# Second-layer tail: lifting h' out of PSUM before the divide, and a new schedule of tail steps inside the next batch's first layer

A Trainium2 kernel in raw Bass, reviewed for correctness before it was run.

## The reference

~~~python
import numpy as np
import jax
import jax.numpy as jnp
def _softmax(x, axis=-1):
    return jax.nn.softmax(x, axis=axis)
def _gelu(x):
    return jax.nn.gelu(x, approximate=True)
def _silu(x):
    return jax.nn.silu(x)
def _sigmoid(x):
    return jax.nn.sigmoid(x)
def _layernorm(x, axis=-1, eps=1e-05):
    m = jnp.mean(x, axis=axis, keepdims=True)
    v = jnp.var(x, axis=axis, keepdims=True)
    return (x - m) / jnp.sqrt(v + eps)
def _scatter_add(tgt, idx, src, axis=0):
    return tgt.at[idx].add(src)
def _segment_sum(src, seg, n):
    return jax.ops.segment_sum(src, seg, n)
kernel_name = 'mk_adj_resnorm_d2_adj_r2_87d675'
def setup_inputs(seed: int=0):
    np.random.seed(seed)
    _w = jnp.asarray
    def _rec_inputs():
        import jax
        import jax.numpy as jnp
        _gk = jax.random.key(seed)
        x = -0.0005207 + 1.001 * jax.random.normal(jax.random.fold_in(_gk, 1), (8, 1024, 128), jnp.float32)
        _a = jax.random.bernoulli(jax.random.fold_in(_gk, 2), 0.0078125, (1024, 1024))
        _a = jnp.logical_or(_a, jnp.swapaxes(_a, -1, -2))
        _a = jnp.logical_or(_a, jnp.eye(1024, dtype=bool))
        adj = _a.astype(jnp.int32)
        return (x, adj)
    x, adj = _rec_inputs()
    def _L0_gnn_setup():
        import jax, jax.numpy as jnp
        import numpy as np
        import math
        CHUNK = 128
        NUM_HEADS = 4
        EPS = 1e-05
        key = jax.random.key(seed)
        ks = jax.random.split(key, 12)
        B, N, F = (4, 1024, 128)
        x = jax.random.normal(ks[0], (B, N, F), dtype=jnp.float32)
        adj_matrix = jax.random.randint(ks[1], (N, N), 0, 2, dtype=jnp.int32)
        s = 1.0 / math.sqrt(F)
        Wq = jax.random.normal(ks[2], (F, F), dtype=jnp.float32) * s
        bq = jnp.zeros((F,), dtype=jnp.float32)
        Wk = jax.random.normal(ks[3], (F, F), dtype=jnp.float32) * s
        bk = jnp.zeros((F,), dtype=jnp.float32)
        Wv = jax.random.normal(ks[4], (F, F), dtype=jnp.float32) * s
        bv = jnp.zeros((F,), dtype=jnp.float32)
        Wo = jax.random.normal(ks[5], (F, F), dtype=jnp.float32) * s
        bo = jnp.zeros((F,), dtype=jnp.float32)
        gamma = jnp.ones((F,), dtype=jnp.float32)
        beta = jnp.zeros((F,), dtype=jnp.float32)
        return {'x': x, 'adj_matrix': adj_matrix, 'Wq': Wq, 'bq': bq, 'Wk': Wk, 'bk': bk, 'Wv': Wv, 'bv': bv, 'Wo': Wo, 'bo': bo, 'gamma': gamma, 'beta': beta}
    _L0_gnn_all = _L0_gnn_setup()
    _L0_gnn_in = {k: v for k, v in _L0_gnn_all.items() if k in ('Wq', 'bq', 'Wk', 'bk', 'Wv', 'bv', 'Wo', 'bo', 'gamma', 'beta')}
    del _L0_gnn_all
    def _L1_gnn_setup():
        import jax, jax.numpy as jnp
        import numpy as np
        ALPHA = 0.2
        key = jax.random.key(seed)
        k1, k2, k3, k4 = jax.random.split(key, 4)
        B, N, Din, Dout = (8, 1024, 128, 128)
        h = jax.random.normal(k1, (B, N, Din), dtype=jnp.float32)
        adj = jax.random.randint(k2, (N, N), 0, 2, dtype=jnp.int32)
        w_bound = float(np.sqrt(6.0 / (Din + Dout)))
        a_bound = float(np.sqrt(6.0 / (2 * Dout + 1)))
        W = jax.random.uniform(k3, (Din, Dout), dtype=jnp.float32, minval=-w_bound, maxval=w_bound)
        a = jax.random.uniform(k4, (2 * Dout, 1), dtype=jnp.float32, minval=-a_bound, maxval=a_bound)
        return {'h': h, 'adj': adj, 'W': W, 'a': a}
    _L1_gnn_all = _L1_gnn_setup()
    _L1_gnn_in = {k: v for k, v in _L1_gnn_all.items() if k in ('W', 'a')}
    del _L1_gnn_all
    return {'x': x, 'adj': adj, 'L0_gnn_Wq': _L0_gnn_in['Wq'], 'L0_gnn_bq': _L0_gnn_in['bq'], 'L0_gnn_Wk': _L0_gnn_in['Wk'], 'L0_gnn_bk': _L0_gnn_in['bk'], 'L0_gnn_Wv': _L0_gnn_in['Wv'], 'L0_gnn_bv': _L0_gnn_in['bv'], 'L0_gnn_Wo': _L0_gnn_in['Wo'], 'L0_gnn_bo': _L0_gnn_in['bo'], 'L0_gnn_gamma': _L0_gnn_in['gamma'], 'L0_gnn_beta': _L0_gnn_in['beta'], 'L1_gnn_W': _L1_gnn_in['W'], 'L1_gnn_a': _L1_gnn_in['a']}
def reference(x, adj, L0_gnn_Wq, L0_gnn_bq, L0_gnn_Wk, L0_gnn_bk, L0_gnn_Wv, L0_gnn_bv, L0_gnn_Wo, L0_gnn_bo, L0_gnn_gamma, L0_gnn_beta, L1_gnn_W, L1_gnn_a):
    import jax
    import jax.numpy as jnp
    def _L0_gnn_ref(x, adj_matrix, Wq, bq, Wk, bk, Wv, bv, Wo, bo, gamma, beta):
        import jax, jax.numpy as jnp
        import numpy as np
        import math
        CHUNK = 128
        NUM_HEADS = 4
        EPS = 1e-05
        B, N, Fin = x.shape
        H = NUM_HEADS
        Dout = Wq.shape[0]
        Dh = Dout // H
        Nc = N // CHUNK
        q = (x @ Wq.T + bq).reshape(B, N, H, Dh).transpose(0, 2, 1, 3)
        k = (x @ Wk.T + bk).reshape(B, N, H, Dh).transpose(0, 2, 1, 3)
        v = (x @ Wv.T + bv).reshape(B, N, H, Dh).transpose(0, 2, 1, 3)
        kc = k.reshape(B, H, Nc, CHUNK, Dh)
        vc = v.reshape(B, H, Nc, CHUNK, Dh)
        scores = jnp.einsum('bhnd,bhjcd->bhnjc', q, kc) / jnp.sqrt(jnp.asarray(Dh, dtype=q.dtype))
        scores = jnp.clip(scores, -10.0, 10.0)
        mask = adj_matrix.reshape(N, Nc, CHUNK)[None, None]
        scores = jnp.where(mask == 0, jnp.asarray(-10.0, scores.dtype), scores)
        attn = jax.nn.softmax(scores, axis=-1)
        ctx = jnp.einsum('bhnjc,bhjcd->bhnd', attn, vc)
        ctx = ctx.transpose(0, 2, 1, 3).reshape(B, N, Dout)
        out = ctx @ Wo.T + bo
        out = out + x
        mu = jnp.mean(out, axis=-1, keepdims=True)
        var = jnp.mean(jnp.square(out - mu), axis=-1, keepdims=True)
        out = (out - mu) * jax.lax.rsqrt(var + EPS) * gamma + beta
        return out
    def _L1_gnn_ref(h, adj, W, a):
        import jax, jax.numpy as jnp
        import numpy as np
        ALPHA = 0.2
        Wh = jnp.matmul(h, W)
        D = W.shape[1]
        e_src = jnp.matmul(Wh, a[:D])
        e_dst = jnp.matmul(Wh, a[D:])
        e = e_src + jnp.swapaxes(e_dst, 1, 2)
        e = jnp.where(e > 0, e, ALPHA * e)
        mask = (adj > 0)[None, :, :]
        e = jnp.where(mask, e, -jnp.inf)
        alpha_w = jax.nn.softmax(e, axis=-1)
        h_prime = jnp.matmul(alpha_w, Wh)
        return jax.nn.elu(h_prime)
    x = _layernorm(x + _L0_gnn_ref(x, adj, L0_gnn_Wq, L0_gnn_bq, L0_gnn_Wk, L0_gnn_bk, L0_gnn_Wv, L0_gnn_bv, L0_gnn_Wo, L0_gnn_bo, L0_gnn_gamma, L0_gnn_beta), axis=-1)
    x = _layernorm(x + _L1_gnn_ref(x, adj, L1_gnn_W, L1_gnn_a), axis=-1)
    return x
_drawn_inputs = setup_inputs
def setup_inputs(seed=0):
    import zlib
    import numpy as np
    out = dict(_drawn_inputs(seed))
    spreads = {'L0_gnn_bq': (0.0, 0.389),
     'L0_gnn_bk': (0.0, 2.0),
     'L0_gnn_bv': (0.0, 0.1),
     'L0_gnn_bo': (0.0, 0.269),
     'L0_gnn_gamma': (1.0, 0.2),
     'L0_gnn_beta': (0.0, 0.1)}
    factors = {}
    for name, (base, spread) in spreads.items():
        noise = np.random.default_rng([zlib.crc32(name.encode()), seed]).standard_normal(out[name].shape)
        drawn = base * np.exp(spread * noise) if base else spread * noise
        out[name] = jnp.asarray(drawn.astype(out[name].dtype))
    for name, factor in factors.items():
        out[name] = (out[name] * factor).astype(out[name].dtype)
    return out
~~~

## The kernel before

This version passed the check below.

Parts that the change does not touch are left out, as marked.

~~~python
import math
from contextlib import ExitStack
import numpy as np
import concourse.bass as bass
from concourse import mybir
F32 = mybir.dt.float32
F32R = mybir.dt.float32r
BF16 = mybir.dt.bfloat16
U8 = mybir.dt.uint8
I32 = mybir.dt.int32
ALU = mybir.AluOpType
ACT = mybir.ActivationFunctionType
AX = mybir.AxisListType
P = 128
HEADS = 4
SCORE_CLIP = 10.0
NEG_SLOPE = 0.2
LN_EPS = 1e-5
TINY = 1e-30
NEG_BIG = -1e30
def build(nc, x, adj, Wq, bq, Wk, bk, Wv, bv, Wo, bo, gamma, beta, W1, a1, out):
    B, N, F = x.shape
    assert F == P and N % P == 0
    NT = N // P
    DH = F // HEADS
    HALF = 512
    NH = N // HALF
    Q = 4
    NQ = N // Q
    assert NT * Q == DH and NT == 8
    SCALE = 1.0 / math.sqrt(DH)
    LO = float(np.exp(np.float32(-SCORE_CLIP)))
    HI = float(np.exp(np.float32(SCORE_CLIP)))
    E_SLOTS = 3
    LAG = 2
    P_SLOTS = 2 * HEADS
    SEL_ROWS = NT * Q * P // N
    EARLY = 4
    CUT = 6
    GROUPS = ((0, 1), (2, 3), (4, 5), (6, 7))
    with ExitStack() as ctx:
        def sb(name, shape, dt=F32):
            return ctx.enter_context(nc.sbuf_tensor(name, shape, dt))
        def sem(name):
            return ctx.enter_context(nc.semaphore(name))
# ... lines 46 to 84 left out
        m_tmp = sb("m_tmp", [P, NT])
        den = sb("den", [P, NT])
        shift_col = m_tmp
        q_hi = u_sb[:, 0, :].bitcast(F32R)
        q_lo = u_sb[:, 1, :].bitcast(F32R)
        k_hi = u_sb[:, 2, :].bitcast(F32R)
        k_lo = u_sb[:, 3, :].bitcast(F32R)
        adj_i = [(u_sb if t < 4 else p_sb)[:, 4 + t % 4, :].bitcast(I32) for t in range(NT)]
        adj_bf = [[p_sb[:, 2 * n + m, 0:N // 2].bitcast(BF16) for m in range(2)] for n in range(2)]
        sel_flat = clip_t[:, 0:SEL_ROWS, :]
# ... lines 95 to 104 left out
        h_exp = u_sb[:, 5, :]
        h1 = u_sb[:, 6, :]
        den_sb = u_sb[:, 7, :]
        z1 = u_sb[:, 7, :]
        out_sb = u_sb[:, 7, :]
        ps = [ctx.enter_context(nc.psum_tensor(f"ps{n}", [P, N], F32)) for n in range(2)]
        ps_u = ctx.enter_context(nc.psum_tensor("ps_u", [P, N], F32))
        ps_rest = ctx.enter_context(nc.psum_tensor("ps_rest", [P, N], F32))
# ... lines 113 to 138 left out
        k_ps = sem("k_ps")
        v_ps = sem("v_ps")
        hi_ready = sem("hi_ready")
        lo_ready = sem("lo_ready")
        v_ready = sem("v_ready")
        q_stacked = sem("q_stacked")
        k_stacked = [sem(f"k_stacked{h}") for h in range(HEADS)]
        scores_ready = sem("scores_ready")
        exp_ready = sem("exp_ready")
        probs_ready = sem("probs_ready")
        u_ready = sem("u_ready")
        u_saved = sem("u_saved")
        sums_done = sem("sums_done")
        r_chain = sem("r_chain")
        r_split = sem("r_split")
        r_ps = sem("r_ps")
        u_scaled = sem("u_scaled")
        added = sem("added")
        o_ps = sem("o_ps")
        xb_ready = sem("xb_ready")
        var_ready = sem("var_ready")
        rstd_ready = sem("rstd_ready")
        act_chain = sem("act_chain")
        dve_chain = sem("dve_chain")
        shift_ready = sem("shift_ready")
        x1_ready = sem("x1_ready")
        x1_more = sem("x1_more")
        x1T_ps = sem("x1T_ps")
        x1T_ready = sem("x1T_ready")
        wh_ps = sem("wh_ps")
        drow_ps = sem("drow_ps")
        sd_ps = sem("sd_ps")
        wh_ready = sem("wh_ready")
        m_ready = sem("m_ready")
        mrow_ps = sem("mrow_ps")
        slope_ready = sem("slope_ready")
        shifted = sem("shifted")
        exp1_ready = sem("exp1_ready")
        probs1_ready = sem("probs1_ready")
        h_ps = sem("h_ps")
        hT_ready = sem("hT_ready")
        den_ready = sem("den_ready")
        den_ps = sem("den_ps")
        hp_ps = sem("hp_ps")
        den_inv = sem("den_inv")
        h1_ready = sem("h1_ready")
        elu_exp = sem("elu_exp")
        out_ready = sem("out_ready")
        out_stored = sem("out_stored")
        ADDS = sum(len(g) - 1 for g in GROUPS) + 1
        DVE_CHAIN = 22
        ACT_CHAIN = 4
        def adds_before(j):
            return sum(1 for g in GROUPS for c in g[1:] if c < j)
        TAIL_PE = {4: "turn", 6: "den"}
        TAIL_ACT = {3: "save", 7: "divide", 9: "elu", 19: "rstd"}
        TAIL_DVE = {3: "den", 6: "inverse", 9: "residual", 11: "elu", 13: "stats0", 15: "stats1",
                    17: "variance", 21: "out0", 23: "out1"}
        HELD = {6: (6,), 8: (7, 8, 9)}
        DVE_KEEPS = (0, 2, 4, 6)
        MAX_TILES = (range(0, 6), range(6, NT))
        block = ctx.enter_context(nc.Block())
        @block.sync
        def _(sp):
            sp.dma_start(x_sb[:], x[0].rearrange("(t p) f -> p t f", p=P)).then_inc(x_loaded, 16)
            for n, w in enumerate((Wq, Wk, Wv, Wo, W1)):
                sp.dma_start(w_nat[n], w).then_inc(w_loaded, 16)
            sp.dma_start(a_sb[:, 0:1], a1[0:P, :]).then_inc(b_loaded, 16)
            sp.dma_start(a_sb[:, 1:2], a1[P:2 * P, :]).then_inc(out_stored, 16)
            for t in range(NT):
                sp.dma_start(adj_i[t], adj[t * P:(t + 1) * P, :]).then_inc(adj_loaded[t], 16)
            def stack(i):
                def copies(st, src, quad, h, done):
                    sp.dma_start(st[quad * DH:(quad + 1) * DH, h, :].bitcast(F32),
                                 src[h * DH:(h + 1) * DH, :].bitcast(F32)).then_inc(done, 16)
                for src, quads, done in ((q_hi, (0, 2), hi_ready), (q_lo, (1, 3), lo_ready)):
                    sp.wait_ge(done, i * 2 + 1)
                    for quad in quads:
                        for h in range(HEADS):
                            copies(q_st, src, quad, h, q_stacked)
                sp.wait_ge(hi_ready, i * 2 + 2)
                sp.wait_ge(lo_ready, i * 2 + 2)
                for h in range(HEADS):
                    for quad in range(4):
                        copies(k_st, k_hi if quad < 2 else k_lo, quad, h, k_stacked[h])
            def batch(i, last):
                if not last:
                    sp.wait_ge(xb_ready, i * 2 + 2)
                    sp.dma_start(x_sb[:], x[bass.ds(i + 1, 1)].rearrange("a (t p) f -> p (a t) f", p=P)
                                 ).then_inc(x_loaded, 16)
                    stack(i + 1)
                sp.wait_ge(out_ready, i + 1)
                sp.dma_start(out[bass.ds(i, 1)].rearrange("a (t p) f -> p (a t) f", p=P),
                             out_sb.rearrange("p (t f) -> p t f", f=F)).then_inc(out_stored, 16)
            stack(0)
            with sp.Fori(0, B - 1) as i:
                batch(i, False)
            batch(B - 1, True)
            sp.wait_ge(out_stored, 16 * B + 16)
        @block.gpsimd
        def _(pool):
            pool.memset(ident[:], 0.0).then_inc(memsets, 1)
            pool.memset(ident_bf[:], 0.0).then_inc(memsets, 1)
# ... lines 242 to 271 left out
        def _(act):
# ... lines 273 to 278 left out
            act.wait_ge(wT_ps, 1)
            act.activation(w_t[:, 0:4, :].rearrange("p a f -> p (a f)"), ps_u[:, 0:4 * F], ACT.Copy
                           ).then_inc(wT_ready, 1)
            act.activation(w_t[:, 4, :], ps_u[:, 4 * F:5 * F], ACT.Copy).then_inc(wT_ready, 1)
            def rstd_of(i, k, step):
                act.wait_ge(var_ready, i * 3 + k + 1)
# ... lines 285 to 288 left out
            def save_xT(i):
                act.wait_ge(xT_ps, i + 1)
                act.activation(xT[:], ps[0][:], ACT.Copy).then_inc(xT_ready, 1)
            def high_parts(i):
                act.wait_ge(q_ps, i + 1)
# ... lines 294 to 296 left out
            def save_v(i):
                act.wait_ge(v_ps, i + 1)
                act.activation(v_sb[:].rearrange("p t f -> p (t f)"), ps_u[:], ACT.Copy
                               ).then_inc(v_ready, 1)
            def first_layer(i, tail):
                def save_u(j, half):
                    act.wait_ge(u_ready, i * NT * NH + j * NH + half + 1)
                    if half == 0:
                        if j == 5 and tail:
                            act.wait_ge(out_ready, i)
                        elif j == NT - 1:
                            act.wait_ge(out_stored, i * 16 + 16)
                    act.activation(u_sb[:, j, half * HALF:(half + 1) * HALF],
                                   ps_u[:, half * HALF:(half + 1) * HALF], ACT.Copy).then_inc(u_saved, 1)
                for g in range(NT * HEADS):
                    act.wait_ge(scores_ready, i * NT * HEADS + g + 1)
                    if g >= E_SLOTS:
                        act.wait_ge(probs_ready, i * NT * HEADS + g - E_SLOTS + 1)
                    elif tail:
                        act.wait_ge(probs1_ready, i * NT - (NT - 1 - g) % E_SLOTS)
                    act.activation(e_sb[:, g % E_SLOTS, :], ps[g % 2][:], ACT.Exp, scale=SCALE
                                   ).then_inc(exp_ready, 1)
                    if tail and g in TAIL_ACT:
                        second_end(i - 1, TAIL_ACT[g])
                    j, half = divmod(g - 2 * HEADS - LAG + 1, HEADS)
                    if j >= 0 and half < NH:
                        save_u(j, half)
                saved = max(0, NT * HEADS - 2 * HEADS - LAG + 1)
                for j in range(NT):
                    for half in range(NH):
                        if j * HEADS + half >= saved:
                            save_u(j, half)
            def layers(i, last):
                if not last:
                    save_xT(i + 1)
                rstd_of(i, 0, 1)
                if not last:
                    high_parts(i + 1)
                    save_v(i + 1)
                rstd_of(i, 1, 2)
                act.wait_ge(shift_ready, i + 1)
                for t in range(NT // 2, NT):
                    ins = act.activation(x1[:, t, :], z0[:, t * P:(t + 1) * P], ACT.Identity,
                                         bias=shift_col[:, t:t + 1], scale=rstd_col[:, t:t + 1])
                ins.then_inc(x1_more, 1)
                for half in range(NH):
                    s = slice(half * HALF, (half + 1) * HALF)
                    act.wait_ge(x1T_ps, i * 2 + half + 1)
                    act.activation(x1T[:, s], ps_u[:, s], ACT.Copy).then_inc(x1T_ready, 1)
                act.wait_ge(wh_ps, i + 1)
                act.activation(wh, ps[1][:], ACT.Copy).then_inc(wh_ready, 1)
                def exp1(t):
                    act.wait_ge(shifted, i * NT + t + 1)
                    act.activation(e_sb[:, t % E_SLOTS, :], e_sb[:, t % E_SLOTS, :], ACT.Exp
                                   ).then_inc(exp1_ready, 1)
                for t in range(NT):
                    if t >= E_SLOTS:
                        act.wait_ge(probs1_ready, i * NT + t - E_SLOTS + 1)
                    for n, which in enumerate(((0, HALF), (HALF, N)) if t == 0 else ((0, N),)):
                        s = slice(*which)
                        if t == 0:
                            act.wait_ge(mrow_ps, i * 3 + n + 1)
                        ins = act.activation(e_sb[:, t % E_SLOTS, s], ps[0][:, s], ACT.Identity,
                                             bias=d_slope[:, t:t + 1])
                    ins.then_inc(slope_ready, 1)
                    if t:
                        exp1(t - 1)
                exp1(NT - 1)
            def second_end(i, step):
                if step == "save":
                    act.wait_ge(h_ps, i * 2 + 2)
                    act.activation(hT, ps_u[:], ACT.Copy).then_inc(hT_ready, 1)
                elif step == "divide":
                    act.wait_ge(hp_ps, i + 1)
                    act.wait_ge(den_inv, i + 1)
                    for t in range(NT):
                        ins = act.activation(h1[:, t * P:(t + 1) * P], ps_u[:, t * P:(t + 1) * P],
                                             ACT.Identity, scale=den[:, t:t + 1])
                    ins.then_inc(h1_ready, 1)
                elif step == "elu":
                    act.wait_ge(h1_ready, i + 1)
                    act.activation(h_exp, h1, ACT.Relu, scale=-1.0).then_inc(act_chain, 1)
                    act.wait_ge(act_chain, i * ACT_CHAIN + 3)
                    act.activation(h_exp, h_exp, ACT.Exp, scale=-1.0).then_inc(elu_exp, 1)
                elif step == "rstd":
                    rstd_of(i, 2, 4)
            save_xT(0)
            act.wait_ge(consts, 5 + HEADS)
            act.activation(sel[:].rearrange("p k m -> p (k m)"),
                           sel_flat.rearrange("p a c -> p (a c)"), ACT.Copy).then_inc(sel_ready, 1)
            act.wait_ge(b_loaded, 7 * 16)
            high_parts(0)
            save_v(0)
            act.wait_ge(sel_ready, 1)
            for t in range(NT):
                q = slice(t * P, (t + 1) * P)
                for m, dst, bias, scale in ((0, clip_t, lo_col[:], HI), (1, keep_t, 0.0, 255.0)):
                    if m and t in DVE_KEEPS:
                        continue
                    act.wait_ge(adj_ps, 2 * t + m + 1)
                    act.activation(dst[:, :, q], adj_t(m, t).rearrange("p (c q) -> p c q", q=P),
                                   ACT.Identity, bias=bias, scale=scale
                                   ).then_inc(keep_act if m else clip_made, 1)
            first_layer(0, False)
            with act.Fori(0, B - 1) as i:
                layers(i, False)
                first_layer(i + 1, True)
            layers(B - 1, True)
            for step in TAIL_ACT.values():
                second_end(B - 1, step)
        @block.tensor
        def _(pe):
            pe.wait_ge(ident_ready, 2)
            pe.wait_ge(w_loaded, 5 * 16)
            for n in range(5):
                mm = pe.transpose(ps_u[:, n * F:(n + 1) * F], w_nat[n], ident[:])
            mm.then_inc(wT_ps, 1)
            def turn_x(i):
                pe.wait_ge(x_loaded, i * 16 + 16)
                for t in range(NT):
                    mm = pe.transpose(ps[0][:, t * P:(t + 1) * P], x_sb[:, t, :], ident[:])
                mm.then_inc(xT_ps, 1)
            def queries_keys(i):
                if isinstance(i, int) and i == 0:
                    pe.wait_ge(wT_ready, 2)
                pe.wait_ge(xT_ready, i + 1)
                for n, (dst, done) in enumerate(((ps[1], q_ps), (ps[0], k_ps))):
                    for half in range(NH):
                        s = slice(half * HALF, (half + 1) * HALF)
                        mm = pe.matmul(dst[:, s], w_t[:, n, :], xT[:, s], start=True, stop=True)
                    mm.then_inc(done, 1)
            def values(i):
                for t in range(NT):
                    mm = pe.matmul(ps_u[:, t * P:(t + 1) * P], xT[:, t * P:(t + 1) * P], w_t[:, 2, :],
                                   start=True, stop=True)
                mm.then_inc(v_ps, 1)
            def scores(i, j, h, tail):
                g = j * HEADS + h
                if g == 0:
                    if tail:
                        pe.wait_ge(slope_ready, i * NT)
                    else:
                        pe.wait_ge(lo_ready, i * 2 + 2)
                    pe.wait_ge(q_stacked, i * 4 * HEADS * 16 + 4 * HEADS * 16)
                elif g == 1:
                    if tail:
                        pe.wait_ge(shifted, i * NT)
                else:
                    pe.wait_ge(exp_ready, i * NT * HEADS + g - 1)
                if j == 0:
                    pe.wait_ge(k_stacked[h], i * 4 * 16 + 4 * 16)
                for half in range(NH):
                    s = slice(half * HALF, (half + 1) * HALF)
                    mm = pe.matmul(ps[g % 2][:, s], k_st[:, h, j * P:(j + 1) * P], q_st[:, h, s],
                                   start=True, stop=True)
                mm.then_inc(scores_ready, 1)
            def first_layer(i, tail):
                def probs(j, h):
                    return p_sb[:, (j * HEADS + h) % P_SLOTS, :]
                def times_v(j, half):
                    if j:
                        pe.wait_ge(u_saved, i * NT * NH + (j - 1) * NH + half + 1)
                    elif half == 0:
                        pe.wait_ge(v_ready, i + 1)
                        if tail:
                            pe.wait_ge(h1_ready, i)
                    s = slice(half * HALF, (half + 1) * HALF)
                    for h in range(HEADS):
                        d = slice(h * DH, (h + 1) * DH)
                        mm = pe.matmul(ps_u[d, s], v_sb[:, j, d], probs(j, h)[:, s], start=True, stop=True)
                    mm.then_inc(u_ready, 1)
                def sums(j, quarters):
                    if quarters[0] == 0:
                        pe.wait_ge(probs_ready, i * NT * HEADS + (j + 1) * HEADS)
                    for c in quarters:
                        k = j * Q + c
                        for h in range(HEADS):
                            mm = pe.matmul(chunk_sums[j >= CUT][h * DH:(h + 1) * DH, :],
                                           one_hot[:, DH - 1 - k:2 * DH - 1 - k],
                                           probs(j, h)[:, c * NQ:(c + 1) * NQ],
                                           start=(k in (0, CUT * Q)), stop=(k in (CUT * Q - 1, NT * Q - 1)),
                                           skip_group_check=True)
                    if k in (CUT * Q - 1, NT * Q - 1):
                        mm.then_inc(sums_done, 1)
                for g in range(EARLY if tail else 0, NT * HEADS + HEADS + LAG, 2):
                    if g < NT * HEADS:
                        for n in (g, g + 1):
                            scores(i, n // HEADS, n % HEADS, tail)
                    if tail and g in TAIL_PE:
                        second_end(i - 1, TAIL_PE[g])
                    for n in (HELD.get(g) if tail and g in HELD else (g, g + 1)):
                        j, piece = divmod(n - HEADS - LAG, HEADS)
                        if j == NT - 1 and piece % 2 == 0:
                            if piece == 0:
                                pe.wait_ge(r_split, i * 2 + 1)
                                pe.wait_ge(exp_ready, (i + 1) * NT * HEADS)
                                for k in range(3):
                                    inverse_sums(i, k)
                            else:
                                inverse_sums(i, 3)
                        if j >= 0 and piece < 2:
                            sums(j, (2 * piece, 2 * piece + 1))
                        elif j >= 0:
                            times_v(j, piece - 2)
            def inverse_sums(i, j):
                if j == 0:
                    pe.wait_ge(sel_ready, 1)
                if j == CUT:
                    pe.wait_ge(r_split, i * 2 + 2)
                if j >= 2:
                    pe.wait_ge(u_scaled, i * NT + j - 1)
                for c in range(Q):
                    for n in range(2):
                        mm = pe.matmul(ps[j % 2][:, c * NQ:(c + 1) * NQ], sel[:, j * Q + c, :],
                                       r_part[:, int(j >= CUT), n, :], start=(n == 0), stop=(n == 1))
                mm.then_inc(r_ps, 1)
            def layers(i, last):
                def project(n, half):
                    j = GROUPS[n][-1]
                    final = n == len(GROUPS) - 1
                    if half == 0 and n == 0:
                        pe.wait_ge(u_saved, (i + 1) * NT * NH)
                    if half == 0 or final:
                        pe.wait_ge(added, i * ADDS + adds_before(j + 1) + (half if final else 0))
                    for t in range(half * NT // 2, (half + 1) * NT // 2):
                        mm = pe.matmul(ps_u[:, t * P:(t + 1) * P], parts[n][:, t * P:(t + 1) * P],
                                       w_t[:, 3, :], start=(n == 0 and t == half * NT // 2),
                                       stop=final, skip_group_check=True)
                    if final:
# ... lines 526 to 540 left out
                for half in range(NH):
                    pe.wait_ge((x1_ready, x1_more)[half], i + 1)
                    for t in range(half * NT // 2, (half + 1) * NT // 2):
                        mm = pe.transpose(ps_u[:, t * P:(t + 1) * P], x1[:, t, :], ident[:])
                    mm.then_inc(x1T_ps, 1)
                pe.wait_ge(wa_ready, 1)
# ... lines 547 to 579 left out
                for t in range(NT):
                    if t >= NT - 3 and not last:
                        scores(i + 1, 0, t - NT + 3, True)
                    pe.wait_ge(probs1_ready, i * NT + t + 1)
                    for half in range(NH):
                        s = slice(half * HALF, (half + 1) * HALF)
                        pe.matmul(ps_u[:, s], wh[:, t * P:(t + 1) * P], p_sb[:, t, s],
                                  start=(t == 0), stop=(t == NT - 1), skip_group_check=True)
                    if t == 3:
# ... lines 589 to 593 left out
            def second_end(i, step):
                if step == "den":
                    pe.wait_ge(den_ready, i * 2 + 2)
                    for t in range(NT):
                        mm = pe.matmul(ps_small[:, t:t + 1], den_sb[:, t * P:(t + 1) * P], quad_first[:],
                                       start=True, stop=True)
                    mm.then_inc(den_ps, 1)
                elif step == "turn":
                    pe.wait_ge(hT_ready, i + 1)
                    for t in range(NT):
                        mm = pe.transpose(ps_u[:, t * P:(t + 1) * P], hT[:, t * P:(t + 1) * P], ident[:])
                    mm.then_inc(hp_ps, 1)
            def turn_adj(t):
                pe.wait_ge(adj_cmp, 3 * t + 2)
                for m in range(2):
                    if t:
                        if m == 0:
                            pe.wait_ge(clip_made, t)
                        else:
                            made = [n for n in range(t) if (n in DVE_KEEPS) == (t - 1 in DVE_KEEPS)]
                            pe.wait_ge(keep_dve if t - 1 in DVE_KEEPS else keep_act, len(made))
                    for c in range(NT):
                        mm = pe.transpose(adj_t(m, t)[:, c * P:(c + 1) * P],
# ... lines 617 to 637 left out
            layers(B - 1, True)
            for step in TAIL_PE.values():
                second_end(B - 1, step)
        @block.vector
        def _(dve):
# ... lines 643 to 650 left out
            HALF_TILES = (range(0, NT // 2), range(NT // 2, NT))
            def invert(i, part):
                steps = [i * 6 + part * 3]
                def chain(ins):
                    steps[0] = steps[0] + 1
                    ins.then_inc(r_chain, 1)
                    dve.wait_ge(r_chain, steps[0])
                dve.wait_ge(sums_done, i * 2 + part + 1)
# ... lines 659 to 663 left out
            def first_layer(i, end):
                for g in range(NT * HEADS):
                    j = g // HEADS
                    if g == (CUT + 1) * HEADS:
                        invert(i, 0)
                    if g % HEADS == 0:
                        if j >= 2:
                            dve.wait_ge(u_ready, i * NT * NH + (j - 1) * NH)
                        elif end:
                            dve.wait_ge(h_ps, i * 2 - 1 + j)
                    dve.wait_ge(exp_ready, i * NT * HEADS + g + 1)
                    dve.scalar_tensor_tensor(out=p_sb[:, g % P_SLOTS, :], in0=e_sb[:, g % E_SLOTS, :],
                                             scalar=LO, in1=clip_t[:, j, :], op0=ALU.max,
                                             op1=ALU.min).then_inc(probs_ready, 1)
                    if end and g in TAIL_DVE:
                        end(TAIL_DVE[g])
            def layers(i, last):
                steps = [0]
                def mark(ins):
                    steps[0] += 1
                    ins.then_inc(dve_chain, 1)
                    return steps[0]
                def need(step):
                    dve.wait_ge(dve_chain, i * DVE_CHAIN + step)
                def chain(ins):
                    need(mark(ins))
                def take_stats(src, which):
                    for t in which:
                        ins = dve.bn_stats(stats[:, t, :], src[:, t, :])
                    return ins
                def variance():
                    dve.tensor_tensor(halves[:, 0, :], stats[:, :, 1], stats[:, :, 4], ALU.add)
                    step = mark(dve.tensor_tensor(halves[:, 1, :], stats[:, :, 1], stats[:, :, 4],
# ... lines 697 to 704 left out
                def normalise(src, dst, which):
                    for t in which:
                        ins = dve.tensor_scalar(dst[:, t, :], src[:, t, :], mean[:, t:t + 1],
                                                rstd_col[:, t:t + 1], ALU.subtract, ALU.mult)
                    return ins
                starts = {g[0]: n for n, g in enumerate(GROUPS)}
                group_of = {j: n for n, g in enumerate(GROUPS) for j in g}
                def add(j):
                    n = group_of[j]
                    dve.wait_ge(u_scaled, i * NT + j + 1)
                    if j - 1 not in starts:
                        dve.wait_ge(added, i * ADDS + adds_before(j))
                    for s in (slice(0, N),) if j < NT - 1 else (slice(0, HALF), slice(HALF, N)):
                        dve.tensor_tensor(parts[n][:, s], parts[n][:, s], u_sb[:, j, s], ALU.add
                                          ).then_inc(added, 1)
                for j in range(NT):
# ... lines 721 to 723 left out
                    dve.wait_ge(r_ps, i * NT + j + 1)
                    dst = parts[starts[j]] if j in starts else u_sb[:, j, :]
                    dve.tensor_tensor(dst, u_sb[:, j, :], ps[j % 2][:], ALU.mult).then_inc(u_scaled, 1)
                    if j and j - 1 not in starts:
                        add(j - 1)
                add(NT - 1)
                dve.wait_ge(xb_ready, i * 2 + 2)
                for half in range(NH):
                    s = slice(half * HALF, (half + 1) * HALF)
                    dve.wait_ge(o_ps, i * 2 + half + 1)
                    step = mark(dve.tensor_tensor(y0[:, s], ps_u[:, s], xb[:, s], ALU.add))
                    if half:
                        take_stats(tiles(y0), HALF_TILES[0])
                    else:
                        first = step
                        need(first)
                need(step)
                chain(take_stats(tiles(y0), HALF_TILES[1]))
                variance()
                for t in range(NT):
                    ins = dve.scalar_tensor_tensor(out=tiles(g0)[:, t, :], in0=tiles(y0)[:, t, :],
                                                   scalar=mean[:, t:t + 1], in1=rows[:, 1, :],
                                                   op0=ALU.subtract, op1=ALU.mult)
                chain(ins)
                dve.wait_ge(rstd_ready, i * 3 + 1)
                done = []
                for which in HALF_TILES:
                    for t in which:
                        ins = dve.scalar_tensor_tensor(out=tiles(z0)[:, t, :], in0=tiles(g0)[:, t, :],
                                                       scalar=rstd_col[:, t:t + 1],
                                                       in1=tiles(x_beta)[:, t, :],
                                                       op0=ALU.mult, op1=ALU.add)
                    done.append(mark(ins))
                need(done[0])
                take_stats(tiles(z0), HALF_TILES[0])
                need(done[1])
                chain(take_stats(tiles(z0), HALF_TILES[1]))
                variance()
                dve.wait_ge(rstd_ready, i * 3 + 2)
                dve.scalar_tensor_tensor(out=shift_col[:], in0=mean[:], scalar=-1.0, in1=rstd_col[:],
# ... lines 764 to 769 left out
                for half, which in enumerate(MAX_TILES):
                    w = slice(which[0], which[-1] + 1)
                    for t in which:
                        ins = dve.tensor_tensor_reduce(p_sb[:, t, :], ps_rest[:], bias_n[:, t, :], 1.0,
                                                       NEG_BIG, ALU.add, ALU.max, row_max[:, t:t + 1])
                    if half == 0:
                        dve.wait_ge(sd_ps, i + 1)
                        ins = dve.tensor_copy(sd_col[:].rearrange("p t c -> p (t c)"), ps[0][:, 0:2 * NT])
                    chain(ins)
                    step = mark(dve.tensor_tensor(m_tmp[:, w], row_max[:, w], sd_col[:, w, 0], ALU.add))
                    dve.tensor_scalar(d_slope[:, w], sd_col[:, w, 1], NEG_SLOPE, None, ALU.mult)
# ... lines 781 to 801 left out
                def end(step):
                    if step == "den":
                        dve.wait_ge(h_ps, i * 2 + 2)
                        dve.tensor_copy(den_sb[:, 0:HALF], ps_sum).then_inc(den_ready, 1)
                        dve.tensor_copy(den_sb[:, HALF:N], ps_small).then_inc(den_ready, 1)
                    elif step == "inverse":
                        dve.wait_ge(den_ps, i + 1)
                        dve.reciprocal(den[:], ps_small[:, 0:NT]).then_inc(den_inv, 1)
                    elif step == "residual":
                        dve.wait_ge(h1_ready, i + 1)
                        left["z1"] = mark(dve.scalar_tensor_tensor(
                            out=tiles(z1), in0=tiles(h1), scalar=0.0, in1=x1[:], op0=ALU.max,
                            op1=ALU.add))
                    elif step == "elu":
                        need(left["z1"])
                        dve.wait_ge(elu_exp, i + 1)
                        left["h1"] = mark(dve.scalar_tensor_tensor(
                            out=h1, in0=h_exp, scalar=-1.0, in1=z1, op0=ALU.add, op1=ALU.add))
                    elif step == "stats0":
                        need(left["h1"])
                        take_stats(tiles(h1), HALF_TILES[0])
                    elif step == "stats1":
                        left["stats"] = mark(take_stats(tiles(h1), HALF_TILES[1]))
                    elif step == "variance":
                        need(left["stats"])
                        variance()
                    elif step == "out0":
                        dve.wait_ge(rstd_ready, i * 3 + 3)
                        normalise(tiles(h1), tiles(out_sb), HALF_TILES[0])
                    elif step == "out1":
                        normalise(tiles(h1), tiles(out_sb), HALF_TILES[1]).then_inc(out_ready, 1)
                        assert steps[0] == DVE_CHAIN, steps
                return end
# ... lines 835 to 863 left out
_INS = ["x", "adj", "L0_gnn_Wq", "L0_gnn_bq", "L0_gnn_Wk", "L0_gnn_bk", "L0_gnn_Wv", "L0_gnn_bv",
        "L0_gnn_Wo", "L0_gnn_bo", "L0_gnn_gamma", "L0_gnn_beta", "L1_gnn_W", "L1_gnn_a"]
def kernel(**inputs):
# ... lines 867 to 872 left out
    for name in _INS:
        a = _np.ascontiguousarray(inputs[name])
        arrays[f"in_{name}"] = a
        args.append(nc.dram_tensor(f"in_{name}", a.shape, _mybir.dt.from_np(a.dtype),
                                   kind="ExternalInput").ap())
    shape = tuple(inputs["x"].shape)
    args.append(nc.dram_tensor("out_dram", shape, _mybir.dt.from_np(_np.dtype("float32")),
# ... lines 880 to 884 left out
~~~

## The change

The tail of the second layer runs interleaved with the next batch's first layer, and `ps_u` used to stay occupied until the denominators were inverted and the divide had read it. The change copies the transposed result from `ps_u` into `h1` as soon as the transposes finish, so `times_v` can take `ps_u` back on the new `hp_saved` semaphore. The denominator matmuls, the reciprocal, the divide (now in place in SBUF, in two halves), the ELU, the statistics and the output steps move to later slots. New waits on `den_ready` and `den_inv` protect the softmax-sum banks, which program order used to protect.

~~~diff
--- before.py
+++ after.py
@@ -180,8 +180,9 @@
         den_ready = sem("den_ready")
         den_ps = sem("den_ps")
         hp_ps = sem("hp_ps")
         den_inv = sem("den_inv")
+        hp_saved = sem("hp_saved")
         h1_ready = sem("h1_ready")
         elu_exp = sem("elu_exp")
         out_ready = sem("out_ready")
         out_stored = sem("out_stored")
@@ -189,12 +190,12 @@
         DVE_CHAIN = 22
         ACT_CHAIN = 4
         def adds_before(j):
             return sum(1 for g in GROUPS for c in g[1:] if c < j)
-        TAIL_PE = {4: "turn", 6: "den"}
-        TAIL_ACT = {3: "save", 7: "divide", 9: "elu", 19: "rstd"}
-        TAIL_DVE = {3: "den", 6: "inverse", 9: "residual", 11: "elu", 13: "stats0", 15: "stats1",
-                    17: "variance", 21: "out0", 23: "out1"}
+        TAIL_PE = {4: "turn", 10: "den"}
+        TAIL_ACT = {3: "save", 6: "lift", 11: "divide0", 12: "divide1", 13: "elu", 21: "rstd"}
+        TAIL_DVE = {3: "den", 10: "inverse", 13: "residual", 15: "elu", 17: "stats0", 18: "stats1",
+                    19: "variance", 23: "out0", 25: "out1"}
         HELD = {6: (6,), 8: (7, 8, 9)}
         DVE_KEEPS = (0, 2, 4, 6)
         MAX_TILES = (range(0, 6), range(6, NT))
         block = ctx.enter_context(nc.Block())
@@ -365,15 +366,21 @@
             def second_end(i, step):
                 if step == "save":
                     act.wait_ge(h_ps, i * 2 + 2)
                     act.activation(hT, ps_u[:], ACT.Copy).then_inc(hT_ready, 1)
-                elif step == "divide":
+                elif step == "lift":
                     act.wait_ge(hp_ps, i + 1)
-                    act.wait_ge(den_inv, i + 1)
-                    for t in range(NT):
-                        ins = act.activation(h1[:, t * P:(t + 1) * P], ps_u[:, t * P:(t + 1) * P],
+                    act.activation(h1, ps_u[:], ACT.Copy).then_inc(hp_saved, 1)
+                elif step in ("divide0", "divide1"):
+                    half = int(step == "divide1")
+                    if half == 0:
+                        act.wait_ge(hp_saved, i + 1)
+                        act.wait_ge(den_inv, i + 1)
+                    for t in range(half * NT // 2, (half + 1) * NT // 2):
+                        ins = act.activation(h1[:, t * P:(t + 1) * P], h1[:, t * P:(t + 1) * P],
                                              ACT.Identity, scale=den[:, t:t + 1])
-                    ins.then_inc(h1_ready, 1)
+                    if half:
+                        ins.then_inc(h1_ready, 1)
                 elif step == "elu":
                     act.wait_ge(h1_ready, i + 1)
                     act.activation(h_exp, h1, ACT.Relu, scale=-1.0).then_inc(act_chain, 1)
                     act.wait_ge(act_chain, i * ACT_CHAIN + 3)
@@ -458,15 +465,17 @@
                         pe.wait_ge(u_saved, i * NT * NH + (j - 1) * NH + half + 1)
                     elif half == 0:
                         pe.wait_ge(v_ready, i + 1)
                         if tail:
-                            pe.wait_ge(h1_ready, i)
+                            pe.wait_ge(hp_saved, i)
                     s = slice(half * HALF, (half + 1) * HALF)
                     for h in range(HEADS):
                         d = slice(h * DH, (h + 1) * DH)
                         mm = pe.matmul(ps_u[d, s], v_sb[:, j, d], probs(j, h)[:, s], start=True, stop=True)
                     mm.then_inc(u_ready, 1)
                 def sums(j, quarters):
+                    if quarters[0] == 0 and tail and j in (0, CUT):
+                        pe.wait_ge(*((den_ready, i * 2) if j == 0 else (den_inv, i)))
                     if quarters[0] == 0:
                         pe.wait_ge(probs_ready, i * NT * HEADS + (j + 1) * HEADS)
                     for c in quarters:
                         k = j * Q + c
~~~

## The check

The check is the build for the chip, then a run in the instruction-level simulator with its race detector on. The run must end, and the outputs must be finite and agree with the reference within bounds. The ways it can end:

A. it passes
B. a data race: two accesses to the same memory (SBUF, PSUM or DRAM) that nothing orders, a PSUM bank conflict among them
C. a semaphore race: a wait that different increments can meet, or an increment or clear that is not ordered with a wait and can change what the wait sees
D. deadlock or hang: instructions wait on each other for ever, whether the build finds the cycle, the simulator stops, or the run times out
E. NaN or inf turns up in an output or on the way
F. wrong values: finite, but they differ from the reference by more than the check allows
G. a read of memory that was never written or still holds another tile's data, or an access out of bounds
H. the build refuses the kernel: no space, an operand or instruction that the hardware rules do not allow, or a check of the builder such as low-precision accumulation
I. the chip stops the program with an error

## The review, before the run

**`ps_u` handed back early.** This is the main risk. The order is ACT `save` reads it, PE `turn` writes it after `hT_ready`, ACT `lift` reads it after `hp_ps`, then `times_v(0, 0)` writes it.
- The last edge is `pe.wait_ge(hp_saved, i)`. Tail i-1 brings `hp_saved` to exactly i.
- The divide no longer reads PSUM, so nothing else holds `ps_u`. `times_v(0, 1)` follows the same wait in program order.

**`h1` = `u_sb[:, 6, :]`.**
- `lift` writes it without the old `den_inv` wait. `hp_ps` implies `hT_ready`, then `h_ps` at 2i, which follows every `probs1_ready`. Layer-phase readers of that slot should therefore be done.
- `divide0` waits on ACT's own `hp_saved` before its in-place read, so the same-engine read-after-write is covered. `divide1` follows it.
- ELU and residual wait for `h1_ready`, which sits on the last of the eight activations. DVE rewrites `h1` only after `elu_exp`.
- `save_u(6)` comes after `save_u(5)`, which waits for `out_ready`.

**`ps_sum` and `ps_small`.** `den` now runs at PE g=10, after `sums(0)` at g=6 and g=8.
- `sums(0)` could overwrite a bank the DVE is still copying. The new wait `den_ready >= i*2` covers both copies.
- `den` uses `start=True` while the `chunk_sums[0]` group is open. That clears written-bits over a whole 2 KiB bank, so `chunk_sums[0]` must not share a bank with `ps_small`.
- The definitions are hidden. However, each of the two names is copied as 512 fp32 columns, one full bank each.
- The old version also let `sums(0)` run against the reciprocal of `ps_small` with no wait. That would have collided if they shared a bank.
- `chunk_sums[1]` at j=CUT now waits for `den_inv >= i`. This matches it lying in `ps_small`.

**`den_sb` / `z1` / `out_sb` = `u_sb[:, 7, :]`.** PE reads `den_sb` at g=10. DVE waits for `den_ps` in `inverse` before `residual` overwrites the slot at g=13. `save_u(7)` still waits for `out_stored`.

**Deadlock walk, tail trip.**
- ACT `save` after exp 3 enables `turn` at PE g=4. `lift` after exp 6 needs only that `turn`.
- PE g=8 issues scores 8 and 9, which need exp 6 and 7. It finishes `sums(0)`, then `times_v(0)` needs `lift`, which has run.
- DVE g=8 needs two `u_ready` counts, both made there. ACT saves u0 after exps 9 and 10.
- PE g=10 issues scores 10 and 11 (exps 8 and 9), then `den`. DVE `inverse` after probs 10 needs that `den`.
- ACT `divide0` after exp 11 needs probs 8 and `den_inv`, both earlier. `divide1` follows exp 12.
- DVE `residual` at 13 needs `divide1`. ACT ELU is at 13 and DVE `elu` at 15.
- `variance` at 19 precedes ACT `rstd` at 21, which precedes `out0` at 23. `out1` at 25 precedes ACT's `out_ready` wait at g=29 and `invert` at DVE g=28. There is no cycle.

**Final batch.** Dictionary order gives save, lift, divide0, divide1, elu, rstd on ACT and turn, den on PE. The order is consistent.

**Counts.**
- `h1_ready`, `den_inv` and `hp_saved` each rise by one per batch, and `den_ready` by two.
- `act_chain` still meets ELU as step 3 and rstd as step 4.
- DVE marks keep their order and their total of 22.
- `hp_saved` has one producer, ACT, in order.

**Small state.** `den` is read by the divides before `h1_ready`, and the next reciprocal follows a DVE wait on it. `mean`, `rstd_col` and `stats` are not reused before `layers`.

**Numerics.** An fp32 copy followed by a per-partition scale gives the same values as scaling directly from PSUM. No read is of unwritten data: `lift` fills all 1024 columns.

**Least trusted place.** The `den` matmuls inside the open `chunk_sums[0]` accumulation, because the bank layout is inferred. Second is the later read of `x1`, whose allocation is hidden.

Chances: A 88%, B 4%, C 1%, D 2%, E 0.5%, F 3%, G 0.5%, H 0.5%, I 0.5%.

Forecast: A.

## The result

The version passed the check.

## An earlier try

An earlier version of this change failed with a data race:

~~~text
PsumBankConflict: PSUM bank conflict (core 0): PE WRITE(ps_rest) and the earlier DVE READ(ps_rest) both use PSUM bank 6, partitions 0-31, and nothing orders them: the earlier instruction is DVE instruction #187 and engine PE is only synchronized with DVE instructions through #186. Two engines may not access one 2048-byte PSUM bank within the same 32-partition quadrant at the same time, reads included and whether or not their bytes overlap (here partitions 0-127 on DVE and 0-31 on PE): the bank is one single-ported RAM per partition and the hardware does not arbitrate. On trn2 the NEFF runs to completion and NRT reports TRAINIUM_NC_ERROR_TYPE_PSUM_COLLISION (NRT_EXEC_COMPLETED_WITH_ERR, code 1004), a colliding read can return corrupted data and a colliding Activation or DVE write is mostly dropped; measured for every pairing of a PE write, an Activation read or write and a DVE read or write in one block, clean across quadrants and across banks. Order the two with a semaphore wait, or put them on different banks. (neuron-cc's scheduler fences such pairs, in a pass concourse does not run; Tile serializes the accesses to each PSUM bank.)
[cut]
~~~

From that version to this one:

~~~diff
--- before.py
+++ after.py
@@ -467,18 +467,20 @@
                         pe.wait_ge(v_ready, i + 1)
                         if tail:
                             pe.wait_ge(hp_saved, i)
                     s = slice(half * HALF, (half + 1) * HALF)
                     for h in range(HEADS):
                         d = slice(h * DH, (h + 1) * DH)
                         mm = pe.matmul(ps_u[d, s], v_sb[:, j, d], probs(j, h)[:, s], start=True, stop=True)
                     mm.then_inc(u_ready, 1)
                 def sums(j, quarters):
+                    if quarters[0] == 0 and tail and j in (0, CUT):
+                        pe.wait_ge(*((den_ready, i * 2) if j == 0 else (den_inv, i)))
                     if quarters[0] == 0:
                         pe.wait_ge(probs_ready, i * NT * HEADS + (j + 1) * HEADS)
                     for c in quarters:
                         k = j * Q + c
                         for h in range(HEADS):
                             mm = pe.matmul(chunk_sums[j >= CUT][h * DH:(h + 1) * DH, :],
                                            one_hot[:, DH - 1 - k:2 * DH - 1 - k],
                                            probs(j, h)[:, c * NQ:(c + 1) * NQ],
                                            start=(k in (0, CUT * Q)), stop=(k in (CUT * Q - 1, NT * Q - 1)),
~~~

## Which parts matter

Each of these was run through the same check:

- the change without its part at lines 369 to 375 (from `elif step == "divide":`) of the kernel before: deadlocked ("DeadlockException: Deadlock detected! / simulate(): machine quiescent with 40 timeline(s) still parked — deadlock: /   core 0 I-1710: parked on DeviceAcquire { device: Engine { engine: PE, component: WAIT_STAGE }, role: OTHER, parts: DeviceParts { mask: 65535, mode: 0 } }")
- the change without its part at lines 462 to 462 (from `pe.wait_ge(h1_ready, i)`) of the kernel before: deadlocked ("DeadlockException: Deadlock detected! / simulate(): machine quiescent with 40 timeline(s) still parked — deadlock: /   core 0 I-1734: parked on DeviceAcquire { device: Engine { engine: PE, component: WAIT_STAGE }, role: OTHER, parts: DeviceParts { mask: 65535, mode: 0 } }")

## Why

**`sums(0)` against the DVE copies of the old denominators.** The earlier try decides this one. The only lines added since then are `if quarters[0] == 0 and tail and j in (0, CUT):` and the wait below it.
- Before the change, PE ran `den` at g=6, and its `den_ready` wait stood ahead of `sums(0)` in the same pass. With `den` moved to g=10, `sums(0)` still starts at g=6 (`HELD = {6: (6,), ...}`: n=6 gives j=0, piece 0).
- The latest DVE edge left was `probs_ready` for tile 0, met by the DVE operation at g=3. The DVE copies follow that operation (`TAIL_DVE = {3: "den", ...}`).
- The tool names PE WRITE(ps_rest) against an earlier DVE READ(ps_rest) in bank 6. PE was ordered only through the DVE instruction just before that read. This fits the copy of `ps_sum` right after the g=3 operation, though #187 itself is not counted out here. The PE partitions 0-31 fit the h=0 matmul, since DH is 32.
- Tail i-1 brings `den_ready` to 2i, so `(den_ready, i * 2)` covers both copies.

**The `ps_u` handover.** `lift` copies `ps_u` to `h1` and raises `hp_saved`. PE waits `pe.wait_ge(hp_saved, i)` before `times_v(0, 0)`. One increment per tail makes the value i exact.

The run with line 462 left as `pe.wait_ge(h1_ready, i)` deadlocked. In code order, the waiter `times_v(0, 0)` stands in PE pass g=8 and `den` in PE pass g=10. `h1_ready` comes from ACT `divide1` after exp 12. `divide0` before it needs `den_inv`, which needs `den_ps` from that later PE pass. Exps 10 to 12 also need scores that PE issues at g=10 and later. PE therefore waits on its own later work. The early release is what allows the later `den`.

**The step names.** The run that kept the old branch also deadlocked. The new tables call "lift", "divide0" and "divide1", and the old branch answers only to "divide". Neither `hp_saved` nor `h1_ready` is ever raised, and `times_v(0, 0)` in the first tail waits for ever. This shows that the tables and branches must change together. It does not test the data path.

**The in-place divide.** `act.wait_ge(hp_saved, i + 1)` on ACT orders the lift's write before the divide's read on the same engine. In the interleaved trips another path gives the same order: `save_u(0, 0)`, after exp 9, waits on `u_ready` from `times_v(0, 0)`, which itself waited for `hp_saved`. In the last batch's tail no such path is printed, so without this wait the same-engine read-after-write would be unordered there (not run). `h1_ready` rises only after the second half, so ELU and residual see all eight tiles.

**`den` inside an open sum.** The `start=True` matmuls into `ps_small` now fall after `sums(0)` has opened its group. In one bank and quadrant they would clear the written-bits, and later sums would overwrite instead of add (not run). The correct outputs indicate that the two banks differ.

**Not settled.** The definitions of `ps_sum`, `ps_small` and `chunk_sums` are among the lines left out. The `den_inv` wait at j=CUT was not tested alone. `probs_ready` for tile 6 is met by the DVE operation at g=27, after the reciprocal at g=10, so that wait looks redundant by count. No timing is shown, so whether the new schedule is faster is open.

## On a chip

The PSUM page of the Trainium skill says that the chip neither arbitrates bank collisions nor guards written-bits, so on a chip this version relies on the same waits and on the hidden bank split. Nothing shown tells whether the simulator models written-bits exactly as the silicon does, or its activation results bit for bit. No chip run or timing is shown.

## The review in hindsight

The review forecast a pass, and it held. The deciding step was seeing that moving `den` behind `sums(0)` removed an ordering: "`sums(0)` could overwrite a bank the DVE is still copying. The new wait `den_ready >= i*2` covers both copies." The earlier try failed with a conflict on `ps_rest` that fits exactly this place when those lines were missing.

The deadlock walk was also sound. Its step "`times_v(0)` needs `lift`, which has run" is the edge whose replacement by `h1_ready` deadlocked.

One small flaw is real. The review took the `den_inv` wait at j=CUT as matching `chunk_sums[1]` lying in `ps_small`, without checking whether it was needed. Counting `probs_ready` for tile 6 (28 operations of the trip, the last at DVE g=27) against the reciprocal at g=10 suggests that the order already held. The wait is then weak evidence for the layout.

## What to carry to other kernels

When a step moves later on an engine, list every wait inside it and ask which later instructions relied on that wait through program order; each that no other edge still orders needs a wait ahead of its access (one before the first can serve them all) or, for a PSUM bank conflict, a different bank. When a buffer is released earlier, change the waiter to the new semaphore as well, because the old one may now depend on work that the waiter itself issues later. On PSUM, check the bank and quadrant as well as the addresses, since reads count in a conflict.
